# A change to a kernel

A Trainium2 kernel in Tile for eight cores. Each change is traced through the code before it is run; then its result is given, and at the end why.

## The inputs

From the reference program:

~~~python
kernel_name = 'mk_xattn_ffn_d1_seqx_r4_e16a37'
~~~

The reference program's inputs, by name, type and shape, before any split over the cores:

~~~text
x: bfloat16 [128, 128, 256]
ctx_1024: bfloat16 [128, 128, 256]
L0_xattn_wq_w: bfloat16 [256, 256]
L0_xattn_wq_b: bfloat16 [256]
L0_xattn_wk_w: bfloat16 [256, 256]
L0_xattn_wk_b: bfloat16 [256]
L0_xattn_wv_w: bfloat16 [256, 256]
L0_xattn_wv_b: bfloat16 [256]
L0_xattn_wo_w: bfloat16 [256, 256]
L0_xattn_wo_b: bfloat16 [256]
L0_ffn_Wg: bfloat16 [8, 256]
L0_ffn_ln_scale: bfloat16 [8, 256]
L0_ffn_ln_bias: bfloat16 [8, 256]
L0_ffn_W1: bfloat16 [8, 256, 64]
L0_ffn_b1: bfloat16 [8, 64]
L0_ffn_W2: bfloat16 [8, 64, 256]
L0_ffn_b2: bfloat16 [8, 256]
~~~

## The kernel

This version passes the check below.

~~~python
from concourse import mybir
from concourse.bass import MemoryType
from concourse.libnrt import PhysicalAddress, get_dma_mask_from_physical, logical_to_physical_core_id
BF = mybir.dt.bfloat16
F32 = mybir.dt.float32
EN = mybir.EngineType
ALU = mybir.AluOpType
ACTF = mybir.ActivationFunctionType
AX = mybir.AxisListType
C8 = ("core_a", "core_b", "hbm")
EPS = 1e-5
BIG = 1e30
PRE = "L0_xattn_"
FF = "L0_ffn_"
def input_shard_spec():
    return {"x": (C8, None, None), "ctx_1024": (C8, None, None)}
def kernel(tc, ins, outs):
    nc = tc.nc
    out = outs[0]
    x_d, c_d = ins["x"], ins["ctx_1024"]
    V, S, T, G = nc.vector, nc.scalar, nc.tensor, nc.gpsimd
    NG, GB = 8, 2
    GT = GB * 128
    NB = NG * GB
    from contextlib import ExitStack
    with ExitStack() as es:
        cp = es.enter_context(tc.sbuf_pool(name="const", bufs=1))
        wp = es.enter_context(tc.sbuf_pool(name="work", bufs=2))
        ps = es.enter_context(tc.tile_pool(name="psS", bufs=1, space=MemoryType.PSUM))
        po_p = es.enter_context(tc.tile_pool(name="psO", bufs=1, space=MemoryType.PSUM))
        pm = es.enter_context(tc.tile_pool(name="psM", bufs=3, space=MemoryType.PSUM))
        def mm_tile(shape, dt=F32):
            return pm.tile(shape, dt, tag="M", name="pm")
        xg, cg = [None] * NG, [None] * NG
        def load(g):
            cg[g] = cp.tile([128, GB, 256], BF, name=f"c{g}")
            xg[g] = cp.tile([128, GB, 256], BF, name=f"x{g}")
            nc.sync.dma_start(out=xg[g][:], in_=x_d[GB * g : GB * g + GB].rearrange("b t d -> t b d"))
            nc.sync.dma_start(out=cg[g][:], in_=c_d[GB * g : GB * g + GB].rearrange("b t d -> t b d"))
        load(0)
        ident = cp.tile([128, 128], BF, name="ident")
        G.memset(ident[:], 0.0)
        G.affine_select(out=ident[:], in_=ident[:], pattern=[[-1, 128]], compare_op=ALU.not_equal,
                        fill=1.0, base=0, channel_multiplier=1)
        warm = cp.tile([1, 2], F32, name="warm")
        G.memset(warm[:], 0.0)
        S.activation(out=warm[:, 1:2], in_=warm[:, 0:1], func=ACTF.Exp)
        wnat = {}
        for nme in ("wk", "wq", "wv", "wo"):
            w = cp.tile([128, 2, 256], BF, name=nme + "_n")
            nc.scalar.dma_start(out=w[:], in_=ins[f"{PRE}{nme}_w"].rearrange("(k p) d -> p k d", p=128))
            wnat[nme] = w
        w1n = cp.tile([128, 2, 8, 64], BF, name="w1n")
        w2n = cp.tile([128, 4, 256], BF, name="w2n")
        sA = cp.tile([128, 256], BF, name="sA")
        sB = cp.tile([128, 256], BF, name="sB")
        b2p = cp.tile([128, 256], BF, name="b2p")
        bqc = cp.tile([128, 2], BF, name="bqc")
        bvc = cp.tile([128, 2], BF, name="bvc")
        bor = cp.tile([1, 256], BF, name="bor")
        b1r = cp.tile([1, 512], BF, name="b1r")
        nc.sync.dma_start(out=bqc[:], in_=ins[PRE + "wq_b"].rearrange("(k p) -> p k", p=128))
        load(1)
        nc.sync.dma_start(out=bvc[:], in_=ins[PRE + "wv_b"].rearrange("(k p) -> p k", p=128))
        nc.sync.dma_start(out=bor[:], in_=ins[PRE + "wo_b"].rearrange("(o d) -> o d", o=1))
        load(2)
        for k in range(2):
            nc.sync.dma_start(out=w1n[:, k], in_=ins[FF + "W1"][:, 128 * k : 128 * k + 128, :].rearrange("e p h -> p e h"))
        G.memset(sA[:], 0.0)
        G.memset(sB[:], 0.0)
        G.memset(b2p[:], 0.0)
        nc.sync.dma_start(out=sA[0:8, :], in_=ins[FF + "ln_bias"][:, :])
        nc.sync.dma_start(out=sB[0:8, :], in_=ins[FF + "ln_scale"][:, :])
        nc.sync.dma_start(out=sB[32:40, :], in_=ins[FF + "Wg"][:, :])
        nc.sync.dma_start(out=b2p[0:8, :], in_=ins[FF + "b2"][:, :])
        nc.sync.dma_start(out=b1r[:], in_=ins[FF + "b1"].rearrange("(o e) h -> o (e h)", o=1))
        load(3)
        nc.sync.dma_start(out=w2n[:], in_=ins[FF + "W2"].rearrange("e h d -> (e h) d").rearrange("(k p) d -> p k d", p=128))
        for g in range(4, NG):
            load(g)
        mhalf = cp.tile([128, GB], F32, name="mhalf")
        G.memset(mhalf[:], -0.5)
        bot = cp.tile([128, 1], F32, name="bot")
        for j in range(4):
            G.memset(bot[32 * j : 32 * j + 32, :], 1.0)
            G.memset(bot[32 * j : 32 * j + 16, :], 0.0)
        desc = cp.tile([128, GB, 8], F32, name="desc")
        G.iota(desc[:], pattern=[[0, GB], [-1, 8]], base=8, channel_multiplier=0,
               allow_small_or_imprecise_dtypes=True)
        onesr = cp.tile([1, 128], BF, name="onesr")
        G.memset(onesr[:], 1.0)
        selr = cp.tile([1, 128], BF, name="selr")
        G.memset(selr[:], 0.0)
        G.memset(selr[:, 0:8], 1.0)
        mskw = cp.tile([128, 512], F32, name="mskw")
        G.memset(mskw[:], 0.0)
        mv3 = mskw[:].rearrange("p (e h) -> p e h", e=8)
        G.affine_select(out=mv3, in_=mv3, pattern=[[-1, 8], [0, 64]], compare_op=ALU.not_equal,
                        fill=BIG, base=-8, channel_multiplier=1)
        va = [cp.tile([128, GB, 16, 17], BF, name=f"va{i}") for i in range(3)]
        for t in va:
            G.memset(t[:, :, :, 16:17], 1.0)
        ohx = [cp.tile([128, GB, 128], BF, name=f"ohx{i}") for i in range(3)]
        for t in ohx:
            G.memset(t[:], 0.0)
        def wT(nme, eng):
            pt = mm_tile([128, 2, 256], BF)
            for m in range(2):
                for k in range(2):
                    T.transpose(pt[:, m, k * 128 : (k + 1) * 128], wnat[nme][:, k, m * 128 : (m + 1) * 128], ident[:])
            w = cp.tile([128, 2, 256], BF, name=nme + "T")
            (S.copy if eng is S else V.tensor_copy)(out=w[:], in_=pt[:])
            return w
        def trans(src, dst, k, eng):
            pt = mm_tile([128, 2, GT], BF)
            for kk in range(2):
                for b in range(GB):
                    T.transpose(pt[:, kk, b * 128 : (b + 1) * 128], src[:, b, kk * 128 : (kk + 1) * 128], ident[:])
                if kk == 0:
                    yield
            (S.copy if eng is S else V.tensor_copy)(out=dst[:], in_=pt[:])
            yield
        def normalize(src, double, dst, eng):
            st = wp.tile([128, GB, 6], F32, name="st")
            mv = wp.tile([128, GB, 2], F32, name="mv")
            rs = wp.tile([128, GB], F32, name="rs")
            for b in range(GB):
                V.bn_stats(out=st[:, b, :], in_=src[:, b, :])
            for b in range(GB):
                V.bn_aggr(out=mv[:, b, :], in_=st[:, b, :])
            s1, s2 = (1.0 + EPS, EPS * EPS) if double else (1.0, EPS)
            G.tensor_scalar(out=rs[:], in0=mv[:, :, 1], scalar1=s1, scalar2=s2, op0=ALU.mult, op1=ALU.add)
            G.tensor_tensor(out=rs[:], in0=rs[:], in1=mhalf[:], op=ALU.pow)
            for b in range(GB):
                eng.tensor_scalar(out=dst[:, b, :], in0=src[:, b, :], scalar1=mv[:, b, 0:1], scalar2=rs[:, b : b + 1],
                                  op0=ALU.subtract, op1=ALU.mult)
        wts = {}
        qT, qo, kT, xres, cTs, xTs, xns = {}, {}, {}, {}, {}, {}, {}
        bqf = cp.tile([128, 2], F32, name="bqf")
        V.tensor_copy(out=bqf[:], in_=bqc[:])
        def A_pre(g):
            xns[g] = wp.tile([128, GB, 256], BF, name="xn")
            normalize(xg[g], False, xns[g], V)
        def A(g):
            cT = wp.tile([128, 2, GT], BF, name="cT")
            yield from trans(cg[g], cT, 0, S if g else V)
            if g == 0:
                wts["wk"] = wT("wk", S)
                yield
            kT[g] = wp.tile([128, 2, GT], BF, name="kT", bufs=3)
            pk = mm_tile([128, 2, GT])
            for m in range(2):
                for k in range(2):
                    T.matmul(pk[:, m], lhsT=wts["wk"][:, k, m * 128 : (m + 1) * 128], rhs=cT[:, k, :], start=k == 0, stop=k == 1)
            S.copy(out=kT[g][:], in_=pk[:])
            yield
            if g == 0:
                wts["wq"] = wT("wq", S)
                yield
            xT = wp.tile([128, 2, GT], BF, name="xT")
            yield from trans(xns[g], xT, 0, V)
            qT[g] = wp.tile([128, 2, GT], BF, name="qT", bufs=3)
            qo[g] = wp.tile([128, 2, GT], BF, name="qo", bufs=3)
            pq = mm_tile([128, 2, GT])
            for m in range(2):
                for k in range(2):
                    T.matmul(pq[:, m], lhsT=wts["wq"][:, k, m * 128 : (m + 1) * 128], rhs=xT[:, k, :], start=k == 0, stop=k == 1)
            V.tensor_tensor(out=qT[g][:], in0=pq[:], in1=bqf[:].unsqueeze(2).to_broadcast([128, 2, GT]), op=ALU.add)
            V.tensor_scalar(out=qo[g][:], in0=qT[g][:], scalar1=bot[:], scalar2=None, op0=ALU.mult)
            yield
            if g == 0:
                wts["wv"] = wT("wv", S)
                yield
            vt = va[g % 3]
            for b2 in range(GB // 2):
                pv = mm_tile([128, 2, 256])
                for i in range(2):
                    b = 2 * b2 + i
                    for k in range(2):
                        T.matmul(pv[:, i, :], lhsT=cT[:, k, b * 128 : (b + 1) * 128], rhs=wts["wv"][:, k, :], start=k == 0, stop=k == 1)
                S.copy(out=vt[:, 2 * b2 : 2 * b2 + 2, :, 0:16], in_=pv[:].rearrange("p b (h d) -> p b h d", h=16))
                yield
        bo = cp.tile([128, 256], F32, name="bo")
        def prep_o():
            wts["wo"] = wT("wo", S)
            bvb = cp.tile([128, 2, 128], BF, name="bvb")
            G.tensor_copy(out=bvb[:], in_=bvc[:].unsqueeze(2).to_broadcast([128, 2, 128]))
            pb = mm_tile([128, 256])
            for k in range(2):
                T.matmul(pb[:], lhsT=bvb[:, k, :], rhs=wts["wo"][:, k, :], start=k == 0, stop=False)
            T.matmul(pb[:], lhsT=onesr[:], rhs=bor[:], start=False, stop=True)
            S.copy(out=bo[:], in_=pb[:])
            yield
        lnT = cp.tile([128, 2, 2, 128], BF, name="lnT")
        w1s = cp.tile([128, 2, 8, 64], BF, name="w1s")
        em = cp.tile([128, 512], BF, name="em")
        def prep_f():
            pt = mm_tile([128, 2, 2, 128], BF)
            for k in range(2):
                T.transpose(pt[:, 0, k, :], sA[:, k * 128 : (k + 1) * 128], ident[:])
                T.transpose(pt[:, 1, k, :], sB[:, k * 128 : (k + 1) * 128], ident[:])
            S.copy(out=lnT[:], in_=pt[:])
            yield
            for k in range(2):
                G.tensor_tensor(out=w1s[:, k], in0=w1n[:, k], in1=lnT[:, 1, k, 0:8].unsqueeze(2).to_broadcast([128, 8, 64]), op=ALU.mult)
            pr = mm_tile([128, 512])
            for k in range(2):
                T.matmul(pr[:], lhsT=lnT[:, 0, k, :], rhs=w1n[:, k].rearrange("p e h -> p (e h)"), start=k == 0, stop=False)
            T.matmul(pr[:], lhsT=selr[:], rhs=b1r[:], start=False, stop=True)
            V.tensor_tensor(out=em[:], in0=pr[:], in1=mskw[:], op=ALU.add)
            yield
        def mkres(g):
            xres[g] = wp.tile([128, GB, 256], F32, name="xres", bufs=3)
            G.tensor_tensor(out=xres[g][:], in0=xg[g][:], in1=bo[:].unsqueeze(1).to_broadcast([128, GB, 256]), op=ALU.add)
        rec = cp.tile([128, NB, 16], F32, name="rec")
        x1, ans, pts, pos = {}, {}, {}, {}
        exps, gelus = {}, {}
        def scores(n):
            g, b = divmod(n, GB)
            bs = slice(b * 128, (b + 1) * 128)
            sp = [ps.tile([128, 2, 4, 128], F32, tag=f"S{hx}", name="sp") for hx in range(2)]
            for m in range(2):
                for p in range(2):
                    for j in range(4):
                        r = slice(32 * j, 32 * j + (32 if p else 16))
                        q = qo[g] if p else qT[g]
                        T.matmul(sp[j // 2][:, j % 2, 2 * m + p, :], lhsT=kT[g][r, m, bs], rhs=q[r, m, bs], start=True, stop=True,
                                 tile_position=(32 * j, 0))
            pts[n] = []
            for hx in range(2):
                pt = wp.tile([128, 2, 4, 128], BF, name=f"pt{hx}")
                e = S.activation(out=pt[:], in_=sp[hx][:], func=ACTF.Exp, scale=0.25)
                exps.setdefault(g, []).append(e)
                pts[n].append(pt)
        def av(n, hx):
            g, b = divmod(n, GB)
            if hx == 0:
                pos[n] = po_p.tile([128, 16, 17], F32, tag="O", name="po")
            for si in range(2):
                for mp in range(4):
                    h = (mp // 2) * 8 + 2 * (2 * hx + si) + mp % 2
                    T.matmul(pos[n][:, h, :], lhsT=pts[n][hx][:, si, mp, :], rhs=va[g % 3][:, b, h, :], start=True, stop=True)
            if hx == 1:
                if b == 0:
                    ans[g] = wp.tile([128, GB, 256], BF, name="an")
                rb = rec[:, n, :]
                V.reciprocal(out=rb, in_=pos[n][:, :, 16])
                V.tensor_tensor(out=ans[g][:, b, :].rearrange("p (h d) -> p h d", h=16), in0=pos[n][:, :, 0:16],
                                in1=rb.unsqueeze(2).to_broadcast([128, 16, 16]), op=ALU.mult)
        hTs, oTs, obs, hids = {}, {}, {}, {}
        def W(g):
            anT = wp.tile([128, 2, GT], BF, name="anT")
            yield from trans(ans[g], anT, 0, V)
            x1[g] = wp.tile([128, GB, 256], BF, name="x1", bufs=8)
            for b2 in range(GB // 2):
                pw = mm_tile([128, 2, 256])
                for i in range(2):
                    b = 2 * b2 + i
                    for k in range(2):
                        T.matmul(pw[:, i, :], lhsT=anT[:, k, b * 128 : (b + 1) * 128], rhs=wts["wo"][:, k, :], start=k == 0, stop=k == 1)
                V.tensor_tensor(out=x1[g][:, 2 * b2 : 2 * b2 + 2, :], in0=pw[:], in1=xres[g][:, 2 * b2 : 2 * b2 + 2, :], op=ALU.add)
                yield
            xh = wp.tile([128, GB, 256], BF, name="xh")
            normalize(x1[g], True, xh, V)
            yield
            yield
            hT = hTs[g] = wp.tile([128, 2, GT], BF, name="hT", bufs=6)
            yield from trans(xh, hT, 0, V)
            pl = mm_tile([128, GB, 8])
            for b in range(GB):
                for k in range(2):
                    T.matmul(pl[:, b, :], lhsT=hT[:, k, b * 128 : (b + 1) * 128], rhs=lnT[:, 1, k, 32:40], start=k == 0, stop=k == 1)
            mx = wp.tile([128, GB], F32, name="mx")
            eq = wp.tile([128, GB, 8], F32, name="eq")
            V.tensor_reduce(out=mx[:], in_=pl[:], axis=AX.X, op=ALU.max)
            V.tensor_tensor(out=eq[:], in0=pl[:], in1=mx[:].unsqueeze(2).to_broadcast([128, GB, 8]), op=ALU.is_ge)
            V.tensor_tensor(out=eq[:], in0=eq[:], in1=desc[:], op=ALU.mult)
            V.tensor_reduce(out=mx[:], in_=eq[:], axis=AX.X, op=ALU.max)
            oh = wp.tile([128, GB, 8], F32, name="oh")
            V.tensor_tensor(out=oh[:], in0=eq[:], in1=mx[:].unsqueeze(2).to_broadcast([128, GB, 8]), op=ALU.is_equal)
            ox = ohx[g % 3]
            V.tensor_copy(out=ox[:, :, 0:8], in_=oh[:])
            V.tensor_scalar(out=ox[:, :, 8:16], in0=oh[:], scalar1=-1.0, scalar2=None, op0=ALU.add)
            yield
            yield
            po = mm_tile([128, GT], BF)
            for b in range(GB):
                T.transpose(po[:, b * 128 : (b + 1) * 128], ox[:, b], ident[:])
            oT = oTs[g] = wp.tile([128, GT], BF, name="oT", bufs=6)
            V.tensor_copy(out=oT[:], in_=po[:])
            yield
        def F1(g):
            hid = hids[g] = wp.tile([128, 4, GT], BF, name="hid", bufs=3)
            ph = ps.tile([128, 4, GT], F32, tag=f"S{g % 2}", name="ph")
            gelus[g] = []
            for mt in range(4):
                T.matmul(ph[:, mt, :], lhsT=em[:, mt * 128 : (mt + 1) * 128], rhs=oTs[g][:], start=True, stop=False)
                for k in range(2):
                    T.matmul(ph[:, mt, :], lhsT=w1s[:, k].rearrange("p e h -> p (e h)")[:, mt * 128 : (mt + 1) * 128], rhs=hTs[g][:, k, :], start=False, stop=k == 1)
                if mt == 1:
                    yield
            gelus[g].append(S.activation(out=hid[:], in_=ph[:], func=ACTF.Gelu))
            yield
        def F2(g):
            ob = wp.tile([128, GB, 256], BF, name="ob", bufs=8)
            obs[g] = ob
            for b2 in range(GB // 2):
                pf = mm_tile([128, 2, 256])
                for i in range(2):
                    b = 2 * b2 + i
                    bs = slice(b * 128, (b + 1) * 128)
                    T.matmul(pf[:, i, :], lhsT=oTs[g][:, bs], rhs=b2p[:], start=True, stop=False)
                    for kt in range(4):
                        T.matmul(pf[:, i, :], lhsT=hids[g][:, kt, bs], rhs=w2n[:, kt, :], start=False, stop=kt == 3)
                    yield
                V.tensor_tensor(out=ob[:, 2 * b2 : 2 * b2 + 2, :], in0=pf[:], in1=x1[g][:, 2 * b2 : 2 * b2 + 2, :], op=ALU.add)
            send(g)
        big = cp.tile([128, 7, NB, 256], BF, name="big")
        es.enter_context(nc.named_scope("main"))
        cc = es.enter_context(tc.collective(replica_groups=[list(range(8))], shared_outs=[big[:]], sems=NG))
        def send(g):
            gs = slice(GB * g, GB * g + GB)
            for arm in tc.SwitchCoreId([EN.Pool, EN.SP]):
                r = arm.logical % 8
                base = arm.logical - r
                if r == 0:
                    tot = 0
                    for rr in range(1, 8):
                        pp = logical_to_physical_core_id(base + rr, arm.node_id_4, trn_type="TRN2")
                        tot += bin(get_dma_mask_from_physical(pp, arm.pa.phys)).count("1")
                    if g == 0:
                        cc.wait_entry_barrier(synchronizes=[big[:]])
                    nc.sync.dma_start(out=out[gs].rearrange("b t d -> t b d"), in_=obs[g][:])
                    cc.wait_inc(cc.sems[g], tot, acquire=[big[:, :, gs, :]])
                    for rr in range(1, 8):
                        o = NB * rr + GB * g
                        nc.sync.dma_start(out=out[o : o + GB].rearrange("b t d -> t b d"), in_=big[:, rr - 1, gs, :])
                else:
                    tp = logical_to_physical_core_id(base, arm.node_id_4, trn_type="TRN2")
                    pa = PhysicalAddress.from_phys(tp, node_id=arm.node_id_4)
                    cc.remote_dma(big[:, r - 1, gs, :], obs[g][:], remote_sem=cc.sems[g], pid=pa.pnc, routing_id=pa.rid,
                                  dma_engine_mask=get_dma_mask_from_physical(arm.pa.phys, tp))
        def after(a, b):
            tc.add_manual_dep(a.ins, b.ins.name,
                              mybir.DependencyInfo(mybir.DependencyClass.NoSync, mybir.DependencyReason.DATA), reason="table order")
        def run(*gens):
            for gen in gens:
                for _ in gen:
                    pass
        def chain(*gens):
            for gen in gens:
                yield from gen
        def mix(*gens):
            gens = list(gens)
            while gens:
                for gen in list(gens):
                    if next(gen, "end") == "end":
                        gens.remove(gen)
                    else:
                        yield
        def steps(ns, filler, per):
            def take(k):
                for _ in range(k):
                    if next(filler, "end") == "end":
                        return
            for n in ns:
                scores(n)
                last_av()
                take(per)
                av(n, 0)
                pend.append(n)
                take(per)
            for _ in filler:
                pass
        pend = []
        def last_av():
            if pend:
                av(pend.pop(), 1)
        def grp(g, *gens, per=4):
            if g + 2 < NG:
                A_pre(g + 2)
            if g + 1 < NG:
                mkres(g + 1)
            parts = [A(g + 1)] if g + 1 < NG else []
            steps(range(GB * g, GB * g + GB), mix(*parts, *gens), per)
        A_pre(0)
        run(A(0), prep_o())
        A_pre(1)
        mkres(0)
        grp(0, prep_f())
        for g in range(1, 5):
            grp(g, W(g - 1))
        last_av()
        run(mix(chain(F1(0), F1(1)), W(4)))
        run(mix(chain(F1(2), F1(3)), chain(F2(0), F2(1))))
        after(gelus[0][0], exps[4][-1])
        grp(5, chain(F2(2), F2(3)))
        grp(6, W(5))
        grp(7, W(6))
        after(exps[5][0], gelus[3][-1])
        last_av()
        run(mix(chain(F1(4), F1(5), F2(4), F1(6), F2(5), F2(6)), W(7)))
        run(F1(7), F2(7))
        after(gelus[4][0], exps[7][-1])
~~~

## The check

Each version is built for the chip and then run in the instruction-level simulator with its race detector on. The run must end, and the outputs must be finite and agree with the reference within bounds. A version can fail by a data race, a semaphore race, a deadlock, NaN or inf, wrong values, a read of memory that it has not written, or a refusal by the build. The simulator fills memory that was never written with NaN and refuses most reads of bytes that still belong to an earlier tile. Tile gives a tile its slot at its first write; tiles of one tag take their slots in the order in which the code first writes them, while other ready work may be reordered; a deadlock over slots is found when the kernel is built. The race detector takes semaphore waits and drains, with what follows from them, as order. Queue order serves between TensorE's matmuls and transposes, except in the row-tile case below; on another engine it does not order a compute instruction's write after an earlier compute instruction's read, whatever the distance. It also counts as data races, when nothing orders them, two engines on one PSUM bank and 32-partition quadrant, reads included; two matmuls from different row tiles of one tiling mode into one bank and quadrant; and two Pool instructions in which different Q7 cores both read or both write the same 16 partitions, the cores being counted from each operand's start partition. A wait on an engine's compute instruction covers its earlier compute instructions. Most reads of SBUF or PSUM bytes last written under another tensor's name are refused, padding included.

## Change 1, to the kernel above

~~~diff
--- before.py
+++ after.py
@@ -97,92 +97,36 @@
         mv3 = mskw[:].rearrange("p (e h) -> p e h", e=8)
         G.affine_select(out=mv3, in_=mv3, pattern=[[-1, 8], [0, 64]], compare_op=ALU.not_equal,
                         fill=BIG, base=-8, channel_multiplier=1)
-        va = [cp.tile([128, GB, 16, 17], BF, name=f"va{i}") for i in range(3)]
+        va = [cp.tile([128, GB, 16, 17], BF, name=f"va{i}") for i in range(4)]
         for t in va:
             G.memset(t[:, :, :, 16:17], 1.0)
         ohx = [cp.tile([128, GB, 128], BF, name=f"ohx{i}") for i in range(3)]
         for t in ohx:
             G.memset(t[:], 0.0)
+        wts, kT, qT, qo, cTs, xTs, xns, xres = {}, {}, {}, {}, {}, {}, {}, {}
+        x1, ans, pts, pos, anTs, xhs, mvs, rss, hTs, oTs, obs, hids = {}, {}, {}, {}, {}, {}, {}, {}, {}, {}, {}, {}
+        bqf = cp.tile([128, 2], F32, name="bqf")
+        rec = cp.tile([128, NB, 16], F32, name="rec")
+        bo = cp.tile([128, 256], F32, name="bo")
+        lnT = cp.tile([128, 2, 2, 128], BF, name="lnT")
+        w1s = cp.tile([128, 2, 8, 64], BF, name="w1s")
+        em = cp.tile([128, 512], BF, name="em")
+        def copy(eng, **kw):
+            (S.copy if eng is S else V.tensor_copy)(**kw)
         def wT(nme, eng):
             pt = mm_tile([128, 2, 256], BF)
             for m in range(2):
                 for k in range(2):
                     T.transpose(pt[:, m, k * 128 : (k + 1) * 128], wnat[nme][:, k, m * 128 : (m + 1) * 128], ident[:])
-            w = cp.tile([128, 2, 256], BF, name=nme + "T")
-            (S.copy if eng is S else V.tensor_copy)(out=w[:], in_=pt[:])
-            return w
-        def trans(src, dst, k, eng):
+            w = wts[nme] = cp.tile([128, 2, 256], BF, name=nme + "T")
+            copy(eng, out=w[:], in_=pt[:])
+        def trans(src, dst, eng):
             pt = mm_tile([128, 2, GT], BF)
             for kk in range(2):
                 for b in range(GB):
                     T.transpose(pt[:, kk, b * 128 : (b + 1) * 128], src[:, b, kk * 128 : (kk + 1) * 128], ident[:])
-                if kk == 0:
-                    yield
-            (S.copy if eng is S else V.tensor_copy)(out=dst[:], in_=pt[:])
-            yield
-        def normalize(src, double, dst, eng):
-            st = wp.tile([128, GB, 6], F32, name="st")
-            mv = wp.tile([128, GB, 2], F32, name="mv")
-            rs = wp.tile([128, GB], F32, name="rs")
-            for b in range(GB):
-                V.bn_stats(out=st[:, b, :], in_=src[:, b, :])
-            for b in range(GB):
-                V.bn_aggr(out=mv[:, b, :], in_=st[:, b, :])
-            s1, s2 = (1.0 + EPS, EPS * EPS) if double else (1.0, EPS)
-            G.tensor_scalar(out=rs[:], in0=mv[:, :, 1], scalar1=s1, scalar2=s2, op0=ALU.mult, op1=ALU.add)
-            G.tensor_tensor(out=rs[:], in0=rs[:], in1=mhalf[:], op=ALU.pow)
-            for b in range(GB):
-                eng.tensor_scalar(out=dst[:, b, :], in0=src[:, b, :], scalar1=mv[:, b, 0:1], scalar2=rs[:, b : b + 1],
-                                  op0=ALU.subtract, op1=ALU.mult)
-        wts = {}
-        qT, qo, kT, xres, cTs, xTs, xns = {}, {}, {}, {}, {}, {}, {}
-        bqf = cp.tile([128, 2], F32, name="bqf")
-        V.tensor_copy(out=bqf[:], in_=bqc[:])
-        def A_pre(g):
-            xns[g] = wp.tile([128, GB, 256], BF, name="xn")
-            normalize(xg[g], False, xns[g], V)
-        def A(g):
-            cT = wp.tile([128, 2, GT], BF, name="cT")
-            yield from trans(cg[g], cT, 0, S if g else V)
-            if g == 0:
-                wts["wk"] = wT("wk", S)
-                yield
-            kT[g] = wp.tile([128, 2, GT], BF, name="kT", bufs=3)
-            pk = mm_tile([128, 2, GT])
-            for m in range(2):
-                for k in range(2):
-                    T.matmul(pk[:, m], lhsT=wts["wk"][:, k, m * 128 : (m + 1) * 128], rhs=cT[:, k, :], start=k == 0, stop=k == 1)
-            S.copy(out=kT[g][:], in_=pk[:])
-            yield
-            if g == 0:
-                wts["wq"] = wT("wq", S)
-                yield
-            xT = wp.tile([128, 2, GT], BF, name="xT")
-            yield from trans(xns[g], xT, 0, V)
-            qT[g] = wp.tile([128, 2, GT], BF, name="qT", bufs=3)
-            qo[g] = wp.tile([128, 2, GT], BF, name="qo", bufs=3)
-            pq = mm_tile([128, 2, GT])
-            for m in range(2):
-                for k in range(2):
-                    T.matmul(pq[:, m], lhsT=wts["wq"][:, k, m * 128 : (m + 1) * 128], rhs=xT[:, k, :], start=k == 0, stop=k == 1)
-            V.tensor_tensor(out=qT[g][:], in0=pq[:], in1=bqf[:].unsqueeze(2).to_broadcast([128, 2, GT]), op=ALU.add)
-            V.tensor_scalar(out=qo[g][:], in0=qT[g][:], scalar1=bot[:], scalar2=None, op0=ALU.mult)
-            yield
-            if g == 0:
-                wts["wv"] = wT("wv", S)
-                yield
-            vt = va[g % 3]
-            for b2 in range(GB // 2):
-                pv = mm_tile([128, 2, 256])
-                for i in range(2):
-                    b = 2 * b2 + i
-                    for k in range(2):
-                        T.matmul(pv[:, i, :], lhsT=cT[:, k, b * 128 : (b + 1) * 128], rhs=wts["wv"][:, k, :], start=k == 0, stop=k == 1)
-                S.copy(out=vt[:, 2 * b2 : 2 * b2 + 2, :, 0:16], in_=pv[:].rearrange("p b (h d) -> p b h d", h=16))
-                yield
-        bo = cp.tile([128, 256], F32, name="bo")
+            copy(eng, out=dst[:], in_=pt[:])
         def prep_o():
-            wts["wo"] = wT("wo", S)
             bvb = cp.tile([128, 2, 128], BF, name="bvb")
             G.tensor_copy(out=bvb[:], in_=bvc[:].unsqueeze(2).to_broadcast([128, 2, 128]))
             pb = mm_tile([128, 256])
@@ -190,56 +134,97 @@
                 T.matmul(pb[:], lhsT=bvb[:, k, :], rhs=wts["wo"][:, k, :], start=k == 0, stop=False)
             T.matmul(pb[:], lhsT=onesr[:], rhs=bor[:], start=False, stop=True)
             S.copy(out=bo[:], in_=pb[:])
-            yield
-        lnT = cp.tile([128, 2, 2, 128], BF, name="lnT")
-        w1s = cp.tile([128, 2, 8, 64], BF, name="w1s")
-        em = cp.tile([128, 512], BF, name="em")
-        def prep_f():
+        def prep_f1():
             pt = mm_tile([128, 2, 2, 128], BF)
             for k in range(2):
                 T.transpose(pt[:, 0, k, :], sA[:, k * 128 : (k + 1) * 128], ident[:])
                 T.transpose(pt[:, 1, k, :], sB[:, k * 128 : (k + 1) * 128], ident[:])
             S.copy(out=lnT[:], in_=pt[:])
-            yield
             for k in range(2):
                 G.tensor_tensor(out=w1s[:, k], in0=w1n[:, k], in1=lnT[:, 1, k, 0:8].unsqueeze(2).to_broadcast([128, 8, 64]), op=ALU.mult)
+        def prep_f2():
             pr = mm_tile([128, 512])
             for k in range(2):
                 T.matmul(pr[:], lhsT=lnT[:, 0, k, :], rhs=w1n[:, k].rearrange("p e h -> p (e h)"), start=k == 0, stop=False)
             T.matmul(pr[:], lhsT=selr[:], rhs=b1r[:], start=False, stop=True)
             V.tensor_tensor(out=em[:], in0=pr[:], in1=mskw[:], op=ALU.add)
-            yield
+        def stats(key, src):
+            st = wp.tile([128, GB, 6], F32, name="st")
+            mvs[key] = wp.tile([128, GB, 2], F32, name="mv", bufs=6)
+            for b in range(GB):
+                V.bn_stats(out=st[:, b, :], in_=src[:, b, :])
+            for b in range(GB):
+                V.bn_aggr(out=mvs[key][:, b, :], in_=st[:, b, :])
+        def rstd(key, double):
+            rs = rss[key] = wp.tile([128, GB], F32, name="rs", bufs=6)
+            s1, s2 = (1.0 + EPS, EPS * EPS) if double else (1.0, EPS)
+            G.tensor_scalar(out=rs[:], in0=mvs[key][:, :, 1], scalar1=s1, scalar2=s2, op0=ALU.mult, op1=ALU.add)
+            G.tensor_tensor(out=rs[:], in0=rs[:], in1=mhalf[:], op=ALU.pow)
+        def apply(key, src, dst, eng):
+            for b in range(GB):
+                eng.tensor_scalar(out=dst[:, b, :], in0=src[:, b, :], scalar1=mvs[key][:, b, 0:1], scalar2=rss[key][:, b : b + 1],
+                                  op0=ALU.subtract, op1=ALU.mult)
+        def A_ln(g, eng):
+            stats(("a", g), xg[g])
+            rstd(("a", g), False)
+            xns[g] = wp.tile([128, GB, 256], BF, name="xn", bufs=4)
+            apply(("a", g), xg[g], xns[g], eng)
+        def A_ct(g):
+            cTs[g] = wp.tile([128, 2, GT], BF, name="cT", bufs=3)
+            trans(cg[g], cTs[g], S)
+        def A_k(g):
+            kT[g] = wp.tile([128, 2, GT], BF, name="kT", bufs=3)
+            pk = mm_tile([128, 2, GT])
+            for m in range(2):
+                for k in range(2):
+                    T.matmul(pk[:, m], lhsT=wts["wk"][:, k, m * 128 : (m + 1) * 128], rhs=cTs[g][:, k, :], start=k == 0, stop=k == 1)
+            S.copy(out=kT[g][:], in_=pk[:])
+        def A_xt(g, eng):
+            xTs[g] = wp.tile([128, 2, GT], BF, name="xT", bufs=3)
+            trans(xns[g], xTs[g], eng)
+        def A_q(g):
+            qT[g] = wp.tile([128, 2, GT], BF, name="qT", bufs=3)
+            qo[g] = wp.tile([128, 2, GT], BF, name="qo", bufs=3)
+            pq = mm_tile([128, 2, GT])
+            for m in range(2):
+                for k in range(2):
+                    T.matmul(pq[:, m], lhsT=wts["wq"][:, k, m * 128 : (m + 1) * 128], rhs=xTs[g][:, k, :], start=k == 0, stop=k == 1)
+            V.tensor_tensor(out=qT[g][:], in0=pq[:], in1=bqf[:].unsqueeze(2).to_broadcast([128, 2, GT]), op=ALU.add)
+            V.tensor_scalar(out=qo[g][:], in0=qT[g][:], scalar1=bot[:], scalar2=None, op0=ALU.mult)
+        def A_v(g):
+            pv = mm_tile([128, 2, 256])
+            for b in range(GB):
+                for k in range(2):
+                    T.matmul(pv[:, b, :], lhsT=cTs[g][:, k, b * 128 : (b + 1) * 128], rhs=wts["wv"][:, k, :], start=k == 0, stop=k == 1)
+            S.copy(out=va[g % 4][:, :, :, 0:16], in_=pv[:].rearrange("p b (h d) -> p b h d", h=16))
         def mkres(g):
             xres[g] = wp.tile([128, GB, 256], F32, name="xres", bufs=3)
             G.tensor_tensor(out=xres[g][:], in0=xg[g][:], in1=bo[:].unsqueeze(1).to_broadcast([128, GB, 256]), op=ALU.add)
-        rec = cp.tile([128, NB, 16], F32, name="rec")
-        x1, ans, pts, pos = {}, {}, {}, {}
         exps, gelus = {}, {}
-        def scores(n):
+        def scores(r):
+            n, hx = divmod(r, 2)
             g, b = divmod(n, GB)
             bs = slice(b * 128, (b + 1) * 128)
-            sp = [ps.tile([128, 2, 4, 128], F32, tag=f"S{hx}", name="sp") for hx in range(2)]
+            sp = ps.tile([128, 2, 4, 128], F32, tag=f"S{hx}", name="sp")
             for m in range(2):
                 for p in range(2):
-                    for j in range(4):
-                        r = slice(32 * j, 32 * j + (32 if p else 16))
+                    for i in range(2):
+                        j = 2 * hx + i
+                        rw = slice(32 * j, 32 * j + (32 if p else 16))
                         q = qo[g] if p else qT[g]
-                        T.matmul(sp[j // 2][:, j % 2, 2 * m + p, :], lhsT=kT[g][r, m, bs], rhs=q[r, m, bs], start=True, stop=True,
+                        T.matmul(sp[:, i, 2 * m + p, :], lhsT=kT[g][rw, m, bs], rhs=q[rw, m, bs], start=True, stop=True,
                                  tile_position=(32 * j, 0))
-            pts[n] = []
-            for hx in range(2):
-                pt = wp.tile([128, 2, 4, 128], BF, name=f"pt{hx}")
-                e = S.activation(out=pt[:], in_=sp[hx][:], func=ACTF.Exp, scale=0.25)
-                exps.setdefault(g, []).append(e)
-                pts[n].append(pt)
-        def av(n, hx):
+            pts[r] = wp.tile([128, 2, 4, 128], BF, name="pt", bufs=3)
+            exps[r] = S.activation(out=pts[r][:], in_=sp[:], func=ACTF.Exp, scale=0.25)
+        def av(r):
+            n, hx = divmod(r, 2)
             g, b = divmod(n, GB)
             if hx == 0:
                 pos[n] = po_p.tile([128, 16, 17], F32, tag="O", name="po")
             for si in range(2):
                 for mp in range(4):
                     h = (mp // 2) * 8 + 2 * (2 * hx + si) + mp % 2
-                    T.matmul(pos[n][:, h, :], lhsT=pts[n][hx][:, si, mp, :], rhs=va[g % 3][:, b, h, :], start=True, stop=True)
+                    T.matmul(pos[n][:, h, :], lhsT=pts[r][:, si, mp, :], rhs=va[g % 4][:, b, h, :], start=True, stop=True)
             if hx == 1:
                 if b == 0:
                     ans[g] = wp.tile([128, GB, 256], BF, name="an")
@@ -247,29 +232,29 @@
                 V.reciprocal(out=rb, in_=pos[n][:, :, 16])
                 V.tensor_tensor(out=ans[g][:, b, :].rearrange("p (h d) -> p h d", h=16), in0=pos[n][:, :, 0:16],
                                 in1=rb.unsqueeze(2).to_broadcast([128, 16, 16]), op=ALU.mult)
-        hTs, oTs, obs, hids = {}, {}, {}, {}
-        def W(g):
-            anT = wp.tile([128, 2, GT], BF, name="anT")
-            yield from trans(ans[g], anT, 0, V)
+        def W_t(g):
+            anTs[g] = wp.tile([128, 2, GT], BF, name="anT")
+            trans(ans[g], anTs[g], V)
+        def W_o(g):
             x1[g] = wp.tile([128, GB, 256], BF, name="x1", bufs=8)
-            for b2 in range(GB // 2):
-                pw = mm_tile([128, 2, 256])
-                for i in range(2):
-                    b = 2 * b2 + i
-                    for k in range(2):
-                        T.matmul(pw[:, i, :], lhsT=anT[:, k, b * 128 : (b + 1) * 128], rhs=wts["wo"][:, k, :], start=k == 0, stop=k == 1)
-                V.tensor_tensor(out=x1[g][:, 2 * b2 : 2 * b2 + 2, :], in0=pw[:], in1=xres[g][:, 2 * b2 : 2 * b2 + 2, :], op=ALU.add)
-                yield
-            xh = wp.tile([128, GB, 256], BF, name="xh")
-            normalize(x1[g], True, xh, V)
-            yield
-            yield
-            hT = hTs[g] = wp.tile([128, 2, GT], BF, name="hT", bufs=6)
-            yield from trans(xh, hT, 0, V)
+            pw = mm_tile([128, 2, 256])
+            for b in range(GB):
+                for k in range(2):
+                    T.matmul(pw[:, b, :], lhsT=anTs[g][:, k, b * 128 : (b + 1) * 128], rhs=wts["wo"][:, k, :], start=k == 0, stop=k == 1)
+            V.tensor_tensor(out=x1[g][:], in0=pw[:], in1=xres[g][:], op=ALU.add)
+            stats(("w", g), x1[g])
+            rstd(("w", g), True)
+        def W_a(g):
+            xhs[g] = wp.tile([128, GB, 256], BF, name="xh")
+            apply(("w", g), x1[g], xhs[g], V)
+        def W_h(g):
+            hTs[g] = wp.tile([128, 2, GT], BF, name="hT", bufs=6)
+            trans(xhs[g], hTs[g], V)
+        def W_r(g):
             pl = mm_tile([128, GB, 8])
             for b in range(GB):
                 for k in range(2):
-                    T.matmul(pl[:, b, :], lhsT=hT[:, k, b * 128 : (b + 1) * 128], rhs=lnT[:, 1, k, 32:40], start=k == 0, stop=k == 1)
+                    T.matmul(pl[:, b, :], lhsT=hTs[g][:, k, b * 128 : (b + 1) * 128], rhs=lnT[:, 1, k, 32:40], start=k == 0, stop=k == 1)
             mx = wp.tile([128, GB], F32, name="mx")
             eq = wp.tile([128, GB, 8], F32, name="eq")
             V.tensor_reduce(out=mx[:], in_=pl[:], axis=AX.X, op=ALU.max)
@@ -281,40 +266,34 @@
             ox = ohx[g % 3]
             V.tensor_copy(out=ox[:, :, 0:8], in_=oh[:])
             V.tensor_scalar(out=ox[:, :, 8:16], in0=oh[:], scalar1=-1.0, scalar2=None, op0=ALU.add)
-            yield
-            yield
+        def W_x(g):
             po = mm_tile([128, GT], BF)
             for b in range(GB):
-                T.transpose(po[:, b * 128 : (b + 1) * 128], ox[:, b], ident[:])
+                T.transpose(po[:, b * 128 : (b + 1) * 128], ohx[g % 3][:, b], ident[:])
             oT = oTs[g] = wp.tile([128, GT], BF, name="oT", bufs=6)
             V.tensor_copy(out=oT[:], in_=po[:])
-            yield
+        nf = [0]
         def F1(g):
             hid = hids[g] = wp.tile([128, 4, GT], BF, name="hid", bufs=3)
-            ph = ps.tile([128, 4, GT], F32, tag=f"S{g % 2}", name="ph")
-            gelus[g] = []
+            ph = ps.tile([128, 4, GT], F32, tag=f"S{nf[0] % 2}", name="ph")
+            nf[0] += 1
             for mt in range(4):
                 T.matmul(ph[:, mt, :], lhsT=em[:, mt * 128 : (mt + 1) * 128], rhs=oTs[g][:], start=True, stop=False)
                 for k in range(2):
                     T.matmul(ph[:, mt, :], lhsT=w1s[:, k].rearrange("p e h -> p (e h)")[:, mt * 128 : (mt + 1) * 128], rhs=hTs[g][:, k, :], start=False, stop=k == 1)
-                if mt == 1:
-                    yield
-            gelus[g].append(S.activation(out=hid[:], in_=ph[:], func=ACTF.Gelu))
-            yield
-        def F2(g):
-            ob = wp.tile([128, GB, 256], BF, name="ob", bufs=8)
-            obs[g] = ob
-            for b2 in range(GB // 2):
-                pf = mm_tile([128, 2, 256])
-                for i in range(2):
-                    b = 2 * b2 + i
-                    bs = slice(b * 128, (b + 1) * 128)
-                    T.matmul(pf[:, i, :], lhsT=oTs[g][:, bs], rhs=b2p[:], start=True, stop=False)
-                    for kt in range(4):
-                        T.matmul(pf[:, i, :], lhsT=hids[g][:, kt, bs], rhs=w2n[:, kt, :], start=False, stop=kt == 3)
-                    yield
-                V.tensor_tensor(out=ob[:, 2 * b2 : 2 * b2 + 2, :], in0=pf[:], in1=x1[g][:, 2 * b2 : 2 * b2 + 2, :], op=ALU.add)
-            send(g)
+            gelus[g] = S.activation(out=hid[:], in_=ph[:], func=ACTF.Gelu)
+        pfs = {}
+        def F2(g, b):
+            if b == 0:
+                pfs[g] = mm_tile([128, GB, 256])
+            bs = slice(b * 128, (b + 1) * 128)
+            T.matmul(pfs[g][:, b, :], lhsT=oTs[g][:, bs], rhs=b2p[:], start=True, stop=False)
+            for kt in range(4):
+                T.matmul(pfs[g][:, b, :], lhsT=hids[g][:, kt, bs], rhs=w2n[:, kt, :], start=False, stop=kt == 3)
+            if b == GB - 1:
+                obs[g] = wp.tile([128, GB, 256], BF, name="ob", bufs=8)
+                V.tensor_tensor(out=obs[g][:], in0=pfs[g][:], in1=x1[g][:], op=ALU.add)
+                send(g)
         big = cp.tile([128, 7, NB, 256], BF, name="big")
         es.enter_context(nc.named_scope("main"))
         cc = es.enter_context(tc.collective(replica_groups=[list(range(8))], shared_outs=[big[:]], sems=NG))
@@ -340,65 +319,79 @@
                     pa = PhysicalAddress.from_phys(tp, node_id=arm.node_id_4)
                     cc.remote_dma(big[:, r - 1, gs, :], obs[g][:], remote_sem=cc.sems[g], pid=pa.pnc, routing_id=pa.rid,
                                   dma_engine_mask=get_dma_mask_from_physical(arm.pa.phys, tp))
-        def after(a, b):
-            tc.add_manual_dep(a.ins, b.ins.name,
-                              mybir.DependencyInfo(mybir.DependencyClass.NoSync, mybir.DependencyReason.DATA), reason="table order")
-        def run(*gens):
-            for gen in gens:
-                for _ in gen:
-                    pass
-        def chain(*gens):
-            for gen in gens:
-                yield from gen
-        def mix(*gens):
-            gens = list(gens)
-            while gens:
-                for gen in list(gens):
-                    if next(gen, "end") == "end":
-                        gens.remove(gen)
-                    else:
-                        yield
-        def steps(ns, filler, per):
-            def take(k):
-                for _ in range(k):
-                    if next(filler, "end") == "end":
-                        return
-            for n in ns:
-                scores(n)
-                last_av()
-                take(per)
-                av(n, 0)
-                pend.append(n)
-                take(per)
-            for _ in filler:
-                pass
-        pend = []
-        def last_av():
-            if pend:
-                av(pend.pop(), 1)
-        def grp(g, *gens, per=4):
+        NR = 2 * NB
+        plan = {r: [] for r in range(-1, NR + 1)}
+        def at(r, fn, *args):
+            plan[min(max(r, 0), NR)].append((fn, args))
+        for g in range(NG):
+            q = 4 * g
+            if g >= 1:
+                at(q - 4, A_ct, g)
+                at(q - 4, A_xt, g, S)
+                at(q - 3, A_k, g)
+                at(q - 2, A_q, g)
+                at(q - 1, A_v, g)
+            at(q + 3, mkres, g)
             if g + 2 < NG:
-                A_pre(g + 2)
-            if g + 1 < NG:
-                mkres(g + 1)
-            parts = [A(g + 1)] if g + 1 < NG else []
-            steps(range(GB * g, GB * g + GB), mix(*parts, *gens), per)
-        A_pre(0)
-        run(A(0), prep_o())
-        A_pre(1)
-        mkres(0)
-        grp(0, prep_f())
-        for g in range(1, 5):
-            grp(g, W(g - 1))
-        last_av()
-        run(mix(chain(F1(0), F1(1)), W(4)))
-        run(mix(chain(F1(2), F1(3)), chain(F2(0), F2(1))))
-        after(gelus[0][0], exps[4][-1])
-        grp(5, chain(F2(2), F2(3)))
-        grp(6, W(5))
-        grp(7, W(6))
-        after(exps[5][0], gelus[3][-1])
-        last_av()
-        run(mix(chain(F1(4), F1(5), F2(4), F1(6), F2(5), F2(6)), W(7)))
-        run(F1(7), F2(7))
-        after(gelus[4][0], exps[7][-1])
+                at(q, A_ln, g + 2, G)
+            if g < NG - 1:
+                at(q + 5, W_t, g)
+                at(q + 6, W_o, g)
+            if g < NG - 2:
+                at(q + 8, W_a, g)
+                at(q + 9, W_h, g)
+                at(q + 11, W_r, g)
+                at(q + 12, W_x, g)
+        at(1, wT, "wo", S)
+        at(2, prep_o)
+        at(3, prep_f1)
+        at(5, prep_f2)
+        for r0, g0 in ((20, 0), (28, 2)):
+            for i in range(2):
+                for b in range(GB):
+                    at(r0 + 2 * i + b, F2, g0 + i, b)
+        with tc.manual_schedule(engines={EN.PE, EN.Activation, EN.DVE, EN.Pool}):
+            V.tensor_copy(out=bqf[:], in_=bqc[:])
+            A_ln(0, V)
+            wT("wk", S)
+            A_ct(0)
+            wT("wq", S)
+            A_k(0)
+            A_xt(0, V)
+            A_q(0)
+            wT("wv", S)
+            A_v(0)
+            A_ln(1, V)
+            for r in range(NR):
+                if r in (20, 28):
+                    F1((r - 20) // 4)
+                    F1((r - 20) // 4 + 1)
+                scores(r)
+                for fn, args in plan[r]:
+                    fn(*args)
+                if r:
+                    av(r - 1)
+            av(NR - 1)
+            W_t(NG - 1)
+            for fn, args in plan[NR]:
+                fn(*args)
+            W_a(6)
+            W_o(7)
+            F1(4)
+            W_h(6)
+            W_a(7)
+            F1(5)
+            F2(4, 0)
+            F2(4, 1)
+            W_r(6)
+            W_h(7)
+            F2(5, 0)
+            W_x(6)
+            W_r(7)
+            F2(5, 1)
+            F1(6)
+            W_x(7)
+            F1(7)
+            for g in (6, 7):
+                for b in range(GB):
+                    F2(g, b)
~~~

### Trace

1. The diff in order.
- `va` grows from three to four tiles; the dicts and small constant tiles move up; `copy` is new; `wT` stores into `wts`; `trans` loses its yields.
- `prep_f` splits into `prep_f1` and `prep_f2`; `normalize` splits into `stats`, `rstd`, `apply` (tags `st`, `mv` and `rs`, the last two with 6 bufs).
- `A_pre` becomes `A_ln`, and `A` splits into `A_ct`, `A_k`, `A_xt`, `A_q`, `A_v` (`xn` 4 bufs, `cT` and `xT` 3).
- `scores` and `av` work on half blocks r = 0..31; `pt` has one tag of 3 bufs; PSUM tags S0 and S1 alternate.
- `W` splits into six functions. `F1` picks its tag by `nf`. `F2(g, b)` holds a tag M tile across two calls.
- The generators and `after` go; `plan`, `at` and a `tc.manual_schedule` over PE, Activation, DVE and Pool arrive.

2. Space. PSUM: S0 and S1 take 2·4·128·4 = 4096 B each, four banks; O takes 1088 B, one bank; M takes three banks. That is eight, unchanged. SBUF growth is mainly 1088 B for `va`, 2048 for `xn`, 1024 each for `cT` and `xT`, and `pt` falls from 8 KiB to 6 KiB. The growth is small.

3. Does the plan call anything before its input exists? For g=1: `A_ct` and `A_xt` at r=0, `A_k` at 1, `A_q` at 2, `A_v` at 3. `scores(4)` then finds kT[1], qT[1] and qo[1], and `av(4)` runs at r=5. `A_xt(1)` needs xns[1], made by `A_ln(1, V)` ahead of the loop; `A_ln(2, G)` is at 0 and `A_xt(2)` at 4. Middle, g=4: `A_ln` at 8, `A_xt` at 12, `A_q` at 14, `scores(16)`. Last, g=7: `A_ln` at 20, `A_xt` at 24, `A_v` at 27. All in order.

4. Attention output. `av(r - 1)` follows `plan[r]`, so ans[g] is complete after `av(4g+3)`, issued in round 4g+4; `W_t` is at 4g+5. For g=6 that is round 29 after `av(27)` in round 28; for g=7 `W_t(NG - 1)` follows `av(NR - 1)`. `mkres(0)` at 3 follows `prep_o` at 2, which follows `wT("wo")` at 1. `W_o(0)` at 6 finds xres[0]. `mkres(7)` at 31 precedes `W_o(7)` in the tail.

5. FFN inputs. `prep_f1` at 3 writes lnT and w1s, `prep_f2` at 5 writes em. `W_x` is at 12, 16, 20, 24, 28, 32 for g=0..5. `F1(0)` and `F1(1)` at 20 need oT[0] and oT[1]; `F1(2)` and `F1(3)` at 28 need oT[2] (20) and oT[3] (24). `plan[32]` holds `W_x(5)` alone and is run before `F1(4)` and `F1(5)`. In the tail `W_a(6)`, `W_h(6)`, `W_r(6)`, `W_x(6)` precede `F1(6)`, and the same chain for 7 precedes `F1(7)`. Nothing is read unwritten, and each dict key exists by its use.

6. Does a fixed order deadlock over SBUF slots? kT[g+1] is written at 4g+1 while kT[g] lives to 4g+3: two of three. `pt`: `scores(r)` precedes `av(r-1)`, two of three. ans[g+1] is first written in round 4g+6, after `W_t(g)` at 4g+5. hT and oT hold at most four or so of six. `hid` has two live, and `F1(6)` follows `F2(5, 1)`. `x1` and `ob` have eight slots for eight groups. mvs from `W_o` at 4g+6 live to 4g+8, far below six. Each slot is freed by instructions that stand earlier in the code.

7. PSUM tag O: pos[n] is opened by `av(2n)` and read by DVE in `av(2n+1)`, before `av(2n+2)` opens the next. S0 and S1: round 18 uses S0, 19 uses S1, then `F1(0)` S0, `F1(1)` S1, then `scores(20)` S0. Every tenant is read by an earlier Exp or Gelu. In the tail `nf` is 4, so S0, after `scores(30)`.

8. Tag M is the serious place: `pfs[g]` stays open between `F2(g, 0)` and `F2(g, 1)`. Does it starve three slots? After `F2(0, 0)`, last in `plan[20]`, `plan[21]` runs `W_h(3)`, `W_t(4)`, `A_k(6)`, then `F2(0, 1)`. Three tiles come between. If slots went strictly round, `A_k` would ask for the slot of pfs[0], whose release is behind it on PE. The slots, however, come from a free pool at first write: `W_h`'s tile is freed by its DVE copy, which is earlier in code, so `A_k` can take that one. The other spans have two or fewer: `W_r(3)`, `A_v(6)` before `F2(1, 1)`; `W_h(5)`, `W_t(6)` before `F2(2, 1)`; `W_r(5)` before `F2(3, 1)`; `W_x(6)`, `W_r(7)` before `F2(5, 1)`. With a free pool no cycle forms, though this span is the thinnest.

9. Does the second `start=True` in pfs hurt the first half? The PSUM page of the Trainium skill says that `first_mm` clears bits over bank and quadrants and leaves the data. The b=0 group has ended, so its columns stand until the DVE add reads both.

10. Row tiles: `scores` uses j = 2·hx + i and writes `sp[:, i, ...]`; each i spans 4·128·4 = 2048 B, one bank. Row tiles 2hx and 2hx+1 land in different banks, and later rounds keep the same pairing. Between `scores` and `F1` an ACT read separates the writers. The h formula in `av` still matches si = i and mp = 2m+p.

11. New engine use: `apply` with G reads xg, mvs and rss in SBUF and writes bf16 SBUF. GpSimd may not touch PSUM; none of these operands is there. All start at partition 0, so each Q7 core keeps its own partitions. `A_xt` with S copies bf16 PSUM to SBUF, and PSUM reads by ScalarE take any dtype.

12. Removed `after` edges only grouped Exp and Gelu; they carried no data, and ACT order is now written. The first `send` is still g=0, so `wait_entry_barrier` comes first. Sends go 0 to 7, each with its own `cc.sems[g]`. On core 0 a blocked Pool or SP waits for senders which do not wait on later work of core 0. How `manual_schedule` treats the switch arms is not printed.

13. Weighing. Data order, slot counts, banks and row tiles all close. The riskiest new access is `A_k(6)`'s tag M tile while pfs[0] is open, closed by the earlier copy in `W_h(3)` if slots come from a free pool. A slot deadlock at build is the main residual risk; a pass is the forecast.

Verdict before the run: it passes the check (chance of passing: 75 in 100).

### Result

The version passed the check.

## Why change 1 passed

A near version read memory that it had not written, or went out of bounds:

~~~text
concourse.bass_interp.WorkerFailure: Worker process crashed during simulation: 1 (exit code 1), 2 (exit code 1), 3 (exit code 1), 4 (exit code 1), 5 (exit code 1), 6 (exit code 1), 7 (exit code 1), 8 (exit code 1)
Worker 1 raised RuntimeError: Attempt to read data for sbuf tensor bo_219 (id: 52) accessed memory that's uninitialized
(The other workers' errors are in this exception's `raised`, and on stderr.)
~~~

From that version to this one:

~~~diff
--- before.py
+++ after.py
@@ -332,5 +332,5 @@
                 at(q - 2, A_q, g)
                 at(q - 1, A_v, g)
-            at(q + 1, mkres, g)
+            at(q + 3, mkres, g)
             if g + 2 < NG:
                 at(q, A_ln, g + 2, G)
~~~

`mkres` reads `bo[:]` on Pool, and the single write of `bo` is `S.copy(out=bo[:], in_=pb[:])` in `prep_o`. That function is planned by `at(2, prep_o)`, after `at(1, wT, "wo", S)`. The present line `at(q + 3, mkres, g)` puts `mkres(0)` in round 3, so the read is traced after the write and Tile can record the dependency and make Pool wait.

In the near version `at(q + 1, mkres, g)` puts `mkres(0)` in round 1, a round before `prep_o`. Tile tracks dependencies through the access history, and at that moment nothing has written `bo`, so no wait is made. The message "Attempt to read data for sbuf tensor bo_219 (id: 52) accessed memory that's uninitialized" names the tensor but not the reader. The reader is the `tensor_tensor` of `mkres(0)`, since `mkres` is the one reader of `bo`, and for g = 1 round 5 already lies after round 2.

The rule that decides is in the code and the check: a write must stand in the code before the read that needs it. The later end holds too: `W_o(0)`, the first reader of `xres[0]`, is in round 6, and `mkres(7)` in round 31 precedes `W_o(7)` in the tail.

On a chip. No chip run of this version is shown, and a pass in the simulator leaves that open.

The trace in hindsight. Step 4 decided it: "`mkres(0)` at 3 follows `prep_o` at 2" is the order that the near version breaks, although step 13 ranked the tag M span as riskier.

Step 12 is false in "a blocked Pool or SP waits for senders" as far as `cc.wait_inc` goes: it executes nothing and holds no engine. What waits for the count is the later access to `big[:, :, gs, :]`, the output DMAs that core 0 issues on `nc.sync`.

The rounds, byte counts and tile spans of steps 2 to 10 recount correctly, the three tiles between `F2(0, 0)` and `F2(0, 1)` included. The pass settles the doubt of step 8: the build found no slot deadlock. Step 12 left the handling of the switch arms under `manual_schedule` open; the build accepted it.

To carry over. When generators are replaced by a table of rounds, list for each planned function the round of the write behind every tile it reads, the first group above all: here the constant `bo` is made inside the loop and its first reader is ordered by a single offset.
